# A change to a kernel

A Trainium2 kernel in Tile for eight cores. Each change is traced through the code before it is run; then its result is given, and at the end why.

## The inputs

From the reference program:

~~~python
kernel_name = 'mk_decoder_preln_d1_seqx_r8_404d3a'
~~~

The reference program's inputs, by name, type and shape, before any split over the cores:

~~~text
x: bfloat16 [4, 256, 256]
ctx_2048: bfloat16 [4, 256, 256]
L0_attn_w_qkv: bfloat16 [768, 256]
L0_attn_w_o: bfloat16 [256, 256]
L0_ffn_w1: bfloat16 [1024, 256]
L0_ffn_b1: bfloat16 [1024]
L0_ffn_w2: bfloat16 [256, 1024]
L0_ffn_b2: bfloat16 [256]
~~~

## The kernel

This version passes the check below.

~~~python
import numpy as np
import ml_dtypes
from concourse import mybir
import concourse.bass as bass
from concourse.libnrt import PhysicalAddress, get_dma_mask_from_physical, logical_to_physical_core_id
A = mybir.AluOpType
F = mybir.ActivationFunctionType
X = mybir.AxisListType.X
f32 = mybir.dt.float32
bf = mybir.dt.bfloat16
i32 = mybir.dt.int32
ET = mybir.EngineType
f16 = mybir.dt.float16
MAGIC = 1536.0
NEG = -1.0e9
SC32 = float(1.0 / np.sqrt(np.float32(32.0)))
RLO, RHI = 1.0e-19, 1.0e25
SAFE_BITS = int(np.float32(128 * 10).view(np.int32))
def input_shard_spec():
    return {
        "x": (("core_a", "core_b"), None, None),
        "ctx_2048": (("core_a", "core_b"), None, None),
    }
def kernel(tc, ins, outs):
    nc = tc.nc
    V, S, T, G, SP = nc.vector, nc.scalar, nc.tensor, nc.gpsimd, nc.sync
    x, ctx = ins["x"], ins["ctx_2048"]
    wqkv, wo = ins["L0_attn_w_qkv"], ins["L0_attn_w_o"]
    w1, b1, w2, b2 = ins["L0_ffn_w1"], ins["L0_ffn_b1"], ins["L0_ffn_w2"], ins["L0_ffn_b2"]
    out = outs[0]
    mb_np = np.zeros((2, 128, 256), np.float32)
    for h in range(2):
        for p in range(128):
            mb_np[h, p, (64 * h if p < 64 else 128 - 64 * h) + p + 1:] = NEG
    cn_np = np.zeros((2, 128, 672), np.float32)
    cn_np[:, :, 0:128] = mb_np[:, :, 0:128]
    for s in range(2):
        for u in range(2):
            c0 = 128 + 256 * u + 128 * s
            cn_np[:, :, c0:c0 + 128] = np.tile(mb_np[:, 64 * u + 32 * s:64 * u + 32 * s + 32, 128 * u:128 * u + 128], (1, 4, 1))
    cn_np[:, np.arange(128), 640 + np.arange(128) % 32] = 1.0
    cn_d = nc.inline_tensor(cn_np.astype(ml_dtypes.bfloat16), name="cn_d")
    mask_d = nc.inline_tensor(mb_np, name="mask_d")
    ce_np = np.zeros((128, 2, 259), np.float32)
    for mb in range(2):
        ce_np[:, mb, 2:258] = -1.0 / 256
        ce_np[np.arange(128), mb, 2 + 128 * mb + np.arange(128)] += 1.0
    ce_np[:, :, 258] = 1.0 / 256
    ce_d = nc.inline_tensor(ce_np.astype(ml_dtypes.bfloat16), name="ce_d")
    ef = np.array([np.sqrt(256e-11 / (1.0 + 1e-6)), 1e-5 * 16 * np.sqrt(1e-11)])
    ef_hi = ef.astype(ml_dtypes.bfloat16).astype(np.float64)
    ef_lo = (ef - ef_hi).astype(ml_dtypes.bfloat16).astype(np.float64)
    el = [float(np.float64(np.sqrt(256e-5)).astype(ml_dtypes.bfloat16))]
    el.append(np.sqrt(256e-5) - el[0])
    with (
        tc.tile_pool(name="c", bufs=1) as cp,
        tc.tile_pool(name="w", bufs=2) as wp,
        tc.tile_pool(name="pb", bufs=1, space=bass.MemoryType.PSUM) as pb,
        tc.tile_pool(name="pt", bufs=2, space=bass.MemoryType.PSUM) as pt,
    ):
        def bank(tag, name):
            return pb.tile([128, 512], f32, tag=tag, name=name)
        def tbank(tag, name):
            return pb.tile([128, 8, 128], bf, tag=tag, name=name)
        def hbank(tag, name):
            return pb.tile([128, 8, 128], f16, tag=tag, name=name)
        qv = lambda d, s: V.tensor_scalar(d, s, MAGIC, None, A.subtract)
        qs = lambda d, s: S.activation(d, s, F.Copy, bias=-MAGIC)
        cpv = lambda d, s: V.tensor_copy(d, s)
        cps = lambda d, s: S.activation(d, s, F.Copy)
        sgn = lambda d, s: S.activation(d, s, F.Sign)
        every = cp.tile([128, 6, 256], bf, name="every")
        prt = cp.tile([128, 256], bf, name="prt")
        mine = cp.tile([128, 256], bf, name="mine")
        with tc.manual_schedule():
            nhalf = cp.tile([128, 3], f32, name="nhalf")
            V.memset(nhalf[:, 0:1], -0.5)
            V.memset(nhalf[:, 1:2], 0.5)
            V.memset(nhalf[:, 2:3], 127.0)
            warm = cp.tile([128, 512], bf, name="warm")
            V.memset(warm[:], 0.0)
            dum = cp.tile([128, 1], f32, name="dum")
            ident_t = cp.tile([128, 128], bf, name="ident_t")
            ident = ident_t[:]
            G.memset(ident, 0.0)
            G.affine_select(out=ident, in_=ident, compare_op=A.not_equal, fill=1.0, base=0, pattern=[[-1, 128]], channel_multiplier=1)
            ident16 = cp.tile([128, 128], f16, name="ident16")
            G.tensor_copy(ident16[:], ident)
            ident127 = cp.tile([128, 128], bf, name="ident127")
            G.tensor_scalar(ident127[:], ident, 127.0, None, A.mult)
            xa = cp.tile([128, 2, 256], bf, name="xa")
            SP.dma_start(out=xa[:], in_=x[0, :, :].rearrange("(t p) d -> p t d", p=128))
            wq = cp.tile([128, 6, 256], bf, name="wq")
            for q, e0 in ((S, 0), (SP, 2), (SP, 4)):
                q.dma_start(out=wq[:, e0:e0 + 2, :], in_=wqkv[128 * e0:128 * e0 + 256, :].rearrange("(t p) d -> p t d", p=128))
            wot = cp.tile([128, 2, 256], bf, name="wot")
            SP.dma_start(out=wot[:], in_=wo[:, :].rearrange("(t p) d -> p t d", p=128))
            S.add_instruction(mybir.InstLoadActFuncSet(act_func_set_id=6, name=nc.get_next_instruction_name(), engine=ET.Activation))
            S.activation(dum[:], nhalf[:, 0:1], F.Exp)
            hv = V.partition_id() % 2
            hid = SP.partition_id() % 2
            cst = cp.tile([128, 672], bf, name="cst")
            SP.dma_start(out=cst[:], in_=cn_d[bass.ds(hid, 1), :, :].rearrange("o p k -> (o p) k"))
            xo = cp.tile([128, 256], bf, name="xo")
            cx = cp.tile([128, 256], bf, name="cx")
            def own_rows(q, idx, t, s):
                q.dma_start(out=t[0:64, :], in_=s[0, bass.ds(idx * 64, 64), :])
                q.dma_start(out=t[64:128, :], in_=s[0, bass.ds(192 - idx * 64, 64), :])
            cen_t = cp.tile([128, 2, 259], bf, name="cen_t")
            SP.dma_start(out=cen_t[:], in_=ce_d[:, :, :])
            w1t = cp.tile([128, 8, 256], bf, name="w1t")
            SP.dma_start(out=w1t[:], in_=w1[:, :].rearrange("(t p) d -> p t d", p=128))
            own_rows(SP, hid, xo, x)
            w2t = cp.tile([128, 2, 1024], bf, name="w2t")
            SP.dma_start(out=w2t[:], in_=w2[:, :].rearrange("(t p) d -> p t d", p=128))
            own_rows(SP, hid, cx, ctx)
            b1r = cp.tile([128, 1024], bf, name="b1r")
            b2b = cp.tile([128, 256], bf, name="b2b")
            maskb = cp.tile([128, 256], f32, name="maskb")
            wqTz = cp.tile([128, 2, 2, 2, 128], bf, name="wqTz")
            V.memset(wqTz[:], 0.0)
            oneb = cp.tile([128, 1], bf, name="oneb")
            V.memset(oneb[:], 1.0)
            Vs = cp.tile([128, 2, 8, 4, 16], bf, name="Vs")
            G.memset(Vs[:], 0.0)
            onesP = cp.tile([128, 4, 16], bf, name="onesP")
            G.memset(onesP[:], 0.0)
            G.memset(onesP[:, 0:4:3, :], 1.0)
            cxT = cp.tile([128, 2, 4, 33], bf, name="cxT")
            V.memset(cxT[:, :, :, 32:33], 1.0)
            z = cp.tile([128, 259], bf, name="z")
            zlo = cp.tile([128, 259], bf, name="zlo")
            for i in range(2):
                V.memset(z[:, i:i + 1], float(ef_hi[i]))
                V.memset(zlo[:, i:i + 1], float(ef_lo[i]))
            hh = cp.tile([128, 1029], f32, name="hh")
            V.memset(hh[:, 0:1], float(np.sqrt(1024e-6)))
            V.memset(hh[:, 1028:1029], float(1e-5 * 32 * 1e-3))
            E = cp.tile([128, 49, 64], bf, name="E")
            oneM = cp.tile([128, 128], bf, name="oneM")
            G.memset(oneM[:], 2.0 ** -18)
            epsr = cp.tile([128, 259], bf, name="epsr")
            G.memset(epsr[:], 0.0)
            for i in range(2):
                G.memset(epsr[32 * i:32 * i + 1, 0:1], float(el[i] * 2.0 ** 18))
            hl = cp.tile([128, 128], bf, name="hl")
            G.memset(hl[:], 0.0)
            G.memset(b1r[:], 0.0)
            SP.dma_start(out=b1r[0:1, :], in_=b1[:].unsqueeze(0))
            SP.dma_start(out=b2b[:], in_=b2[:].unsqueeze(0).broadcast_to((128, 256)))
            SP.dma_start(out=maskb[:], in_=mask_d[bass.ds(hid, 1), :, :].rearrange("o p k -> (o p) k"))
            def dummy(n, d):
                for i in range(n):
                    T.matmul(d[:], warm[:, 0:128], warm[:], start=True, stop=True)
            dummy(5, bank("s0", "dm"))
            st1 = cp.tile([128, 2, 9], f32, name="st1")
            for t in (st1[:, 0, :], st1[:, 1, :]):
                V.memset(t[:, 6:8], 0.0)
                V.memset(t[:, 8:9], 256e-5)
            mv1 = cp.tile([128, 2, 2], f32, name="mv1")
            rr = cp.tile([128, 2], f32, name="rr1")
            def rstd(dst, var, scale=1.0):
                lv = wp.tile([128, 2], f32, tag="lv", name="lv")
                n = dst.shape[1]
                S.activation(lv[:, 0:n], var, F.Ln, scale=scale)
                S.activation(dst, lv[:, 0:n], F.Exp, scale=-0.5)
            V.bn_stats(st1[:, 0, 0:6], xa[:, 0, :])
            V.bn_stats(st1[:, 1, 0:6], xa[:, 1, :])
            V.bn_aggr(mv1[:, 0, :], st1[:, 0, :])
            V.bn_aggr(mv1[:, 1, :], st1[:, 1, :])
            xm = cp.tile([128, 2, 256], bf, name="xm")
            for t in range(2):
                V.tensor_scalar(xm[:, t, :], xa[:, t, :], mv1[:, t, 0:1], None, A.subtract)
            lv1 = cp.tile([128, 2], f32, name="lv1")
            for t in range(2):
                S.activation(lv1[:, t:t + 1], mv1[:, t, 1:2], F.Ln)
            for t in range(2):
                S.activation(rr[:, t:t + 1], lv1[:, t:t + 1], F.Exp, scale=-0.5)
            wqT = cp.tile([128, 2, 4, 128], bf, name="wqT")
            def wtr(p, e0, split):
                v = p[:, 0:4, :].rearrange("p (d t) (i c) -> p d t i c", d=2, i=2)
                for i in range(2):
                    for dt in range(2):
                        T.transpose(v[:, dt, :, i, :] if split else p[:, 2 * dt + i, :], wq[:, e0 + i, 128 * dt:128 * dt + 128], ident)
            pqw = tbank("po", "pqw")
            pkw = pt.tile([128, 8, 128], bf, tag="pt", name="pkw")
            pxs = [tbank("mm", "pxl"), tbank("s3", "pxh")]
            wtr(pqw, 0, True)
            p4 = pqw[:, 0:4, :].rearrange("p (d e) (a b c) -> p d (e a) b c", d=2, b=2, c=16)
            for par in range(2):
                cps(wqTz[:, :, par, :, :].rearrange("p d e (a b c) -> p d (e a) b c", b=2, c=16)[:, :, :, par, :],
                    p4[:, :, :, par, :])
            wtr(pkw, 2, True)
            xn = cp.tile([128, 2, 256], bf, name="xn")
            for t in range(2):
                V.tensor_scalar(xn[:, t, :], xm[:, t, :], rr[:, t:t + 1], None, A.mult)
            cpv(wqT[:, :, 0:2, :], pkw[:, 0:4, :].rearrange("p (d e) c -> p d e c", d=2))
            for t in range(2):
                for dt in range(2):
                    T.transpose(pxs[t][:, dt, :], xn[:, t, 128 * dt:128 * dt + 128], ident)
            xnT = cp.tile([128, 2, 256], bf, name="xnT")
            xnTo = cp.tile([128, 2, 128], bf, name="xnTo")
            V.tensor_copy(xnTo[:, :, 0:64], pxs[0][:, 0:2, bass.ds(hv * 64, 64)])
            cps(xnT[:, :, 0:128], pxs[0][:, 0:2, :])
            V.tensor_copy(xnTo[:, :, 64:128], pxs[1][:, 0:2, bass.ds(64 - hv * 64, 64)])
            V.tensor_copy(xnT[:, :, 128:256], pxs[1][:, 0:2, :])
            pvw = tbank("s0", "pvw")
            wtr(pvw, 4, False)
            cpv(wqT[:, :, 2:4, :], pvw[:, 0:4, :].rearrange("p (d e) c -> p d e c", d=2))
            KT = cp.tile([128, 2, 256], bf, name="KT")
            QTz = cp.tile([128, 2, 2, 128], bf, name="QTz")
            def kmm(et, p, k0, k1):
                for dt in range(2):
                    T.matmul(p, wqT[:, dt, et, :], xnT[:, dt, k0:k1], start=dt == 0, stop=dt == 1)
            def qmm(et, pqs):
                for par in range(2):
                    for dt in range(2):
                        T.matmul(pqs[par], wqTz[:, dt, par, et, :], xnTo[:, dt, :], start=dt == 0, stop=dt == 1)
            def masks(sc, p, n, c, u, last=True):
                r0 = 32 * p
                for s in range(2):
                    T.matmul(sc.rearrange("p (h j r) -> p h j r", h=n, r=32)[:, :, s, :],
                             cst[r0:r0 + 32, 128 + 256 * u + 128 * s:256 + 256 * u + 128 * s],
                             cst[r0:r0 + 32, 640:672].unsqueeze(1).broadcast_to((32, n, 32)), start=False, stop=last and s == 1)
            def slo(sc, p, et, start, stop):
                r0 = 32 * p
                T.matmul(sc, KT[r0:r0 + 32, et, 0:128], QTz[r0:r0 + 32, et, :, :].rearrange("p a b -> p (a b)"), start=start, stop=stop)
            def exps(p, b0, n, sc):
                S.activation(E[:, 1 + 12 * p + b0:1 + 12 * p + b0 + n, :].rearrange("k b r -> k (b r)"), sc[:, 0:64 * n], F.Exp, scale=0.25)
            pq0 = [pt.tile([128, 512], f32, tag="pt", name="pq0"), bank("s2", "pq0b")]
            qmm(0, [t[:, 0:128] for t in pq0])
            cps(QTz[:, 0, 0, :], pq0[0][:, 0:128])
            cpv(QTz[:, 0, 1, :], pq0[1][:, 0:128])
            pk0 = pt.tile([128, 512], f32, tag="pt", name="pk0")
            kmm(0, pk0[:, 0:128], 0, 128)
            cps(KT[:, 0, 0:128], pk0[:, 0:128])
            pk1 = bank("po", "pk1")
            kmm(1, pk1[:, 0:256], 0, 256)
            cpv(KT[:, 1, :], pk1[:, 0:256])
            pq1 = bank("mm", "pq1")
            qmm(1, [pq1[:, 0:128], pq1[:, 128:256]])
            cpv(QTz[:, 1, :, :].rearrange("p a b -> p (a b)"), pq1[:, 0:256])
            for p in range(4):
                sc = bank("s%d" % p, "sc1")
                slo(sc[:, 0:256], p, 0, True, False)
                masks(sc[:, 0:256], p, 2, 128, 0)
                exps(p, 0, 4, sc)
            pkh = pt.tile([128, 512], f32, tag="pt", name="pkh")
            kmm(0, pkh[:, 0:128], 128, 256)
            cpv(KT[:, 0, 128:256], pkh[:, 0:128])
            woT = cp.tile([128, 2, 259], bf, name="woT")
            def wo_t(jt, pwo, cpy):
                for t in range(2):
                    T.matmul(pwo[:, 0:259], wot[:, t, 128 * jt:128 * jt + 128], cen_t[:, t, :], start=t == 0, stop=t == 1)
                cpy(woT[:, jt, :], pwo[:, 0:259])
            wo_t(0, pt.tile([128, 512], f32, tag="pt", name="pwo"), cpv)
            wab = cp.tile([128, 2, 2048], bf, name="wab")
            def absw(i, src, a=0, b=2048):
                V.tensor_scalar(wab[:, i, a:b].bitcast(i32), src[:, a:b].bitcast(i32), 0x7FFF7FFF, None, A.bitwise_and)
            def vmm(kt, pv):
                for dt in range(2):
                    T.matmul(pv[:, 0:256], xnT[:, dt, 128 * kt:128 * kt + 128],
                             wqT[:, dt, 2:4, :].rearrange("p a b -> p (a b)"), start=dt == 0, stop=dt == 1)
                V.tensor_copy(Vs[:, kt, :, 0:4:3, :], pv[:, 0:256].rearrange("p (a b d) -> p a b d", a=8, b=2))
            def second(p):
                r0 = 32 * p
                sc = bank(("mm", "s0", "s1", "s2")[p], "sc2")
                slo(sc[:, 0:256], p, 1, True, False)
                masks(sc[:, 0:256], p, 2, 128, 0, False)
                for et in range(2):
                    T.matmul(sc[:, 256 + 128 * et:384 + 128 * et], KT[r0:r0 + 32, et, 128:256],
                             QTz[r0:r0 + 32, et, :, 64:128], start=False, stop=False)
                masks(sc[:, 256:512], p, 4, 64, 1)
                if p < 3:
                    exps(p, 4, 8, sc)
                else:
                    exps(p, 4, 4, sc)
                    exps(p, 8, 4, sc[:, 256:512])
            second(0)
            second(1)
            absw(0, w1t[:].rearrange("p a b -> p (a b)"), 0, 1024)
            vmm(0, bank("po", "pv"))
            second(2)
            second(3)
            absw(0, w1t[:].rearrange("p a b -> p (a b)"), 1024, 2048)
            vmm(1, pt.tile([128, 512], f32, tag="pt", name="pv"))
            TINY = 2.0 ** -126
            cen127 = cp.tile([128, 2, 259], bf, name="cen127")
            G.tensor_scalar(cen127[:], cen_t[:], 127.0, None, A.mult)
            w1s = cp.tile([128, 4, 128], bf, name="w1s")
            G.tensor_scalar(w1s[:], w1t[:, 4:8, 0:128], -TINY, TINY, A.max, A.min)
            w2s = cp.tile([128, 2, 384], bf, name="w2s")
            G.tensor_scalar(w2s[:], w2t[:, :, 0:384], -TINY, TINY, A.max, A.min)
            w1T = cp.tile([128, 2, 8, 128], bf, name="w1T")
            w2T = cp.tile([128, 8, 2, 128], bf, name="w2T")
            def w1half(dt, n=8):
                p = pt.tile([128, 8, 128], bf, tag="pt", name="pw1")
                def tr(ts):
                    for t in ts:
                        T.transpose(p[:, t, :], w1t[:, t, 128 * dt:128 * dt + 128], ident)
                tr(range(n))
                return lambda: tr(range(n, 8)), lambda a=0, b=8: sgn(w1T[:, dt, a:b, :], p[:, a:b, :])
            def w1quart(p, t0, pre):
                for t in range(4):
                    T.transpose(p[:, t, :], w1s[:, t, :] if pre else w1t[:, t0 + t, 0:128], ident)
                if not pre:
                    sgn(w1T[:, 0, t0:t0 + 4, :], p[:, 0:4, :])
                return lambda: V.tensor_scalar(w1T[:, 0, t0:t0 + 4, :], p[:, 0:4, :], 1.0 / TINY, None, A.mult)
            def w2half(hh):
                p = pt.tile([128, 8, 128], bf, tag="pt", name="pw2")
                for o in range(4):
                    for t in range(2):
                        O = 4 * hh + o
                        T.transpose(p[:, 2 * o + t, :], (w2t if O > 2 else w2s)[:, t, 128 * O:128 * O + 128], ident)
                n = 3 if hh == 0 else 0
                d = w2T[:, 4 * hh:4 * hh + 4, :, :].rearrange("p a b c -> p (a b) c")
                if n:
                    V.tensor_scalar(d[:, 0:2 * n, :], p[:, 0:2 * n, :], 1.0 / TINY, None, A.mult)
                return lambda: sgn(d[:, 2 * n:8, :], p[:, 2 * n:8, :])
            wsum = cp.tile([128, 2], f32, name="wsum")
            wmean = cp.tile([128, 2], f32, name="wmean")
            wi = cp.tile([128, 2], f32, name="wi")
            def sumw(i, p, k):
                T.matmul(p[:, 0:128], oneM[:], wab[:, i, 128 * k:128 * k + 128], start=k == 0, stop=k == 15)
            rs = cp.tile([128, 2, 128], f32, name="rs")
            rc = cp.tile([128, 10], f32, name="rc")
            xoT = cp.tile([128, 2, 128], bf, name="xoT")
            cxaT = cp.tile([128, 2, 128], bf, name="cxaT")
            def av_mm(o, ones, gs, lo, ts, start, stop):
                jobs = [(g, t, b) for b in range(2) for t in ts for g in gs]
                for k, (g, t, b) in enumerate(jobs):
                    h, j, e0 = 8 * (g // 2) + 4 * t + 2 * (g % 2) + b, 2 * t + g % 2, 1 + 12 * g
                    w = onesP[:, 2 * b:2 * b + 2, :] if ones else Vs[:, 1 - lo, h // 2, 2 * b:2 * b + 2, :]
                    w = w.rearrange("p b d -> p (b d)")
                    e = E[:, e0 + 4 * t + 2 * b:e0 + 4 * t + 2 * b + 2, :] if lo else E[:, e0 + 8 + 2 * t + b, :].unsqueeze(1)
                    T.matmul(o[32 * j:32 * j + 32, 0 if lo else 64:128], w, e.rearrange("k b r -> k (b r)"),
                             start=start and b == 0, stop=stop and b == 1)
            def o_x(po, dt):
                T.matmul(po[:, 0:259], xoT[:, dt, :], cen_t[:, dt, :], start=dt == 0, stop=False)
            def o_eps(po):
                T.matmul(po[:, 0:259], oneM[:], epsr[:], start=False, stop=False)
            def o_mm(po, dt):
                T.matmul(po[:, 0:259], cxaT[:, dt, :], woT[:, dt, :], start=False, stop=dt == 1)
            wo_t(1, bank("po", "pwo"), cpv)
            pxo = pt.tile([128, 8, 128], bf, tag="pt", name="pxo")
            for dt in range(2):
                T.transpose(pxo[:, dt, :], xo[:, 128 * dt:128 * dt + 128], ident)
            den = [bank("mm", "den"), bank("s0", "den")]
            num = [bank("s3", "num"), bank("s1", "num")]
            for ones, o in ((True, den[0]), (False, num[0])):
                av_mm(o, ones, (0, 1), True, (0, 1), True, False)
                av_mm(o, ones, (0, 1), False, (0, 1), False, True)
            cpv(xoT[:], pxo[:, 0:2, :])
            def normT(dt):
                S.activation(den[dt][:, 128:256], den[dt][:, 0:128], F.Ln)
                S.activation(rs[:, dt, :], den[dt][:, 128:256], F.Exp, scale=-1.0)
                V.tensor_tensor(cxaT[:, dt, :], num[dt][:, 0:128], rs[:, dt, :], A.mult)
            normT(0)
            for ones, o in ((True, den[1]), (False, num[1])):
                av_mm(o, ones, (2,), True, (0, 1), True, False)
                av_mm(o, ones, (2,), False, (0, 1), False, True)
                av_mm(o, ones, (3,), True, (0,), True, False)
                av_mm(o, ones, (3,), True, (1,), True, False)
                av_mm(o, ones, (3,), False, (1, 0), False, True)
            normT(1)
            w1quart(pt.tile([128, 8, 128], bf, tag="pt", name="pw1q"), 0, False)
            po = bank("po", "po")
            for dt in range(2):
                o_x(po, dt)
            o_eps(po)
            o_mm(po, 0)
            o_mm(po, 1)
            pcc = tbank("mm", "pcc")
            for nb in range(2):
                T.transpose(pcc[:, nb, :], cx[:, 128 * nb:128 * nb + 128], ident)
            V.tensor_reduce(rc[:, 8:9], rs[:].rearrange("p a b -> p (a b)"), X, A.max)
            cpv(cxT[:, :, :, 0:32], pcc[:, 0:2, :].rearrange("p n (g c) -> p n g c", g=4))
            pq1 = pt.tile([128, 8, 128], bf, tag="pt", name="pw1q")
            cxr = cp.tile([128, 256], bf, name="cxr")
            def ln2(po, first):
                r = wp.tile([128, 1], f32, tag="r", name="r")
                va = wp.tile([128, 1], f32, tag="va", name="va")
                sq = wp.tile([128, 258], bf, tag="sq", name="sq")
                S.activation(sq[:], po[:, 0:258], F.Square, accum_out=va[:])
                if first:
                    rstd(r[:], va[:], 1.0 / 256)
                else:
                    vm = wp.tile([128, 1], f32, tag="vm", name="vm")
                    V.tensor_scalar(vm[:], va[:], 1.0 / 256, None, A.mult)
                    G.tensor_tensor(r[:], vm[:], nhalf[:, 0:1], A.pow)
                V.tensor_copy(z[:, 2:259], po[:, 2:259])
                for nb in range(2):
                    V.tensor_scalar(cxr[:, 128 * nb:128 * nb + 128], cx[:, 128 * nb:128 * nb + 128], r[:], None, A.mult)
                if first:
                    sgq()
                V.tensor_tensor(zlo[:, 2:259], po[:, 2:259], z[:, 2:259], A.subtract)
            sg1 = w1half(1)[1]
            sgq = w1quart(pq1, 4, True)
            ln2(po, True)
            sg1(0, 6)
            absw(1, w2t[:].rearrange("p a b -> p (a b)"))
            V.tensor_reduce(rc[:, 9:10], rs[:].rearrange("p a b -> p (a b)"), X, A.min)
            EX = cp.tile([128, 4, 2, 256], bf, name="EX")
            xr = cp.tile([128, 2, 4, 32], bf, name="xr")
            scx = []
            for g in (1, 2, 3, 0):
                scx.append((g, bank("s%d" % g, "scx")))
            scx0 = bank("mm", "scx0")
            for nb in range(2):
                for g, sc in scx:
                    r0 = 32 * g
                    T.matmul(scx0[:, 0:256] if (g, nb) == (1, 0) else sc[:, 256 * nb:256 * nb + 256], cxr[r0:r0 + 32, 128 * nb:128 * nb + 128], z[r0:r0 + 32, 2:258],
                             start=True, stop=True)
            sg2a = w2half(0)
            pws = bank("mm", "pws")
            for k in range(3):
                sumw(0, pws, k)
            def cen(k):
                pc = bank(("s1", "s2", "s0")[k], "pc")
                n = 130 if k == 2 else 259
                for i, t in enumerate((z, zlo)):
                    T.matmul(pc[:, 0:n], (ident127 if k else ident_t)[:], t[:, 0:n], start=i == 0, stop=False)
                return pc
            def xadd(k, pc):
                n = 130 if k == 2 else 259
                for mb in range(2):
                    T.matmul(pc[:, 0:n], xr[:, mb, :, :].rearrange("p g c -> p (g c)"), (cen127 if k else cen_t)[:, mb, 0:n], start=False, stop=mb == 1)
            pcs, rxs = [], []
            for i, (g, sc) in enumerate(scx):
                ex = EX[:, g, :, :].rearrange("p a b -> p (a b)")
                for c0, c1 in (((0, 256), (256, 512)) if i == 0 else ((0, 512),)):
                    S.activation(ex[:, c0:c1], (scx0 if (i, c0, c1) == (0, 0, 256) else sc)[:, c0:c1], F.Exp, scale=SC32)
                if i in (0, 3):
                    n = 3 if i == 0 else 1
                    rxs.append(bank("po" if i == 0 else "s3", "prx")[:, 0:66 * n].rearrange("p (m j c) -> p m j c", m=2, j=n))
                for mb in range(2):
                    for nb in range(2):
                        T.matmul(rxs[-1][:, mb, i % 3, :], EX[:, g, nb, 128 * mb:128 * mb + 128], cxT[:, nb, g, :],
                                 start=nb == 0, stop=nb == 1)
                if i > 1:
                    n, g0 = (3, 1) if i == 2 else (1, 0)
                    rcx = rc[:, 0:6] if i == 2 else rc[:, 6:8]
                    rcx = rcx.rearrange("p (m j) -> p m j", m=2)
                    V.reciprocal(rcx, rxs[-1][:, :, :, 32])
                    for m0, m1 in (((0, 2),) if i == 2 else ((0, 1), (1, 2))):
                        V.tensor_tensor(xr[:, m0:m1, g0:g0 + n, :], rxs[-1][:, m0:m1, :, 0:32],
                                        rcx[:, m0:m1, :].unsqueeze(3).broadcast_to((128, m1 - m0, n, 32)), A.mult)
                if i in (0, 3):
                    pcs.append(cen((0, 1, 1, 2)[i]))
                if i == 2:
                    pcs.append(cen(1))
                for k in ((3,), range(4, 8), (8,), range(9, 16))[i]:
                    sumw(0, pws, k)
            S.activation(dum[:], EX[:, 0, 1, 255:256], F.Gelu)
            sg1(6, 8)
            cl = cp.tile([128, 10], f32, name="cl")
            eq = cp.tile([128, 10], bf, name="eq")
            G.tensor_scalar(cl[:], rc[:], RLO, RHI, A.max, A.min)
            V.tensor_reduce(wsum[:, 0:1], pws[:, 0:128], X, A.add)
            V.tensor_tensor(eq[:], cl[:], rc[:], A.is_equal)
            for k, pc in enumerate(pcs):
                xadd(k, pc)
            pw = bank("s3", "pw")
            T.matmul(pw[0:1, 0:10], oneb[:], eq[:], start=True, stop=True)
            fl0 = cp.tile([1, 10], f32, name="fl0")
            fl = cp.tile([1, 1], f32, name="fl")
            sg2 = w2half(1)
            rvs = []
            def ffn(pcs, first):
                pca, pcb, pcc = pcs
                am = wp.tile([128, 1], f32, tag="am", name="am")
                V.tensor_reduce(am[:], pca[:, 1:258], X, A.max, apply_absolute_value=True)
                vs = wp.tile([128, 1], f32, tag="vs", name="vs")
                sq = wp.tile([128, 258], bf, tag="sq", name="sq")
                S.activation(sq[:], pcb[:, 0:258], F.Square, scale=float(np.sqrt(1.0 + 1e-6)), accum_out=vs[:])
                r = wp.tile([128, 1], f32, tag="qr", name="qr")
                see = wp.tile([128, 2], f32, tag="see", name="see")
                if first:
                    V.reciprocal(wi[:, 0:1], wsum[:, 0:1])
                V.tensor_copy(see[:, 0:1], pcc[:, 128:129])
                V.reciprocal(r[:], am[:])
                sd = wp.tile([128, 1], f32, tag="sd", name="sd")
                G.tensor_tensor(sd[:], vs[:], nhalf[:, 1:2], A.pow)
                xq = wp.tile([128, 256], f16, tag="xq", name="xq")
                rw = wp.tile([128, 1], f32, tag="rw", name="rw")
                V.tensor_scalar(xq[:, 0:128], pcc[:, 2:130], r[:], MAGIC, A.mult, A.add)
                S.activation(xq[:, 128:256], pcb[:, 130:258], F.Copy, scale=r[:], bias=MAGIC)
                V.tensor_tensor(rw[:], r[:], wi[:, 0:1], A.mult)
                V.tensor_copy(see[:, 1:2], rw[:])
                if first:
                    S.activation(fl0[:], pw[0:1, 0:10], F.Copy, accum_out=fl[:])
                    sg2a()
                    sg2()
                ia = wp.tile([128, 1], f32, tag="ia", name="ia")
                a1 = wp.tile([128, 1], f32, tag="a1", name="a1")
                V.tensor_tensor(hl[:, 0:1], sd[:], rw[:], A.mult)
                p = [hbank("mm", "pxq"), hbank("s2", "pxq")]
                for dt in range(2):
                    T.transpose(p[dt][:, 0, :], xq[:, 128 * dt:128 * dt + 128], ident16[:])
                xqT = wp.tile([128, 2, 128], bf, tag="xqT", name="xqT")
                qv(xqT[:, 0, :], p[0][:, 0, :])
                qv(xqT[:, 1, :], p[1][:, 0, :])
                V.tensor_tensor(ia[:], sd[:], rw[:], A.mult)
                hlT = wp.tile([128, 128], bf, tag="hlT", name="hlT")
                hs = wp.tile([128, 1024], f32, tag="hs", name="hs")
                hsq = wp.tile([128, 1025], bf, tag="hsq", name="hsq")
                ss = wp.tile([128, 1], f32, tag="ss", name="ss")
                phs = [bank(b, "ph") for b in ("po", "s2", "mm")]
                chunks = ((0, 256), (256, 512), (512, 768), (768, 1024))
                def ff1(c, dt):
                    c0, c1 = chunks[c]
                    T.matmul(phs[c][:, 0:c1 - c0], xqT[:, dt, :], w1T[:, dt, :, :].rearrange("p a b -> p (a b)")[:, c0:c1],
                             start=dt == 0, stop=False)
                ph2 = tbank("s3", "ph2")
                T.transpose(ph2[:, 0, :], hl[:], ident)
                cpv(hlT[:], ph2[:, 0, :])
                V.reciprocal(a1[:], ia[:])
                phs.append(bank("s3", "ph"))
                ff1(0, 0)
                ff1(0, 1)
                ff1(1, 0)
                for c in range(4):
                    if c > 1:
                        ff1(c, 0)
                    if c > 0:
                        ff1(c, 1)
                    T.matmul(phs[c][:, 0:chunks[c][1] - chunks[c][0]], hlT[:], b1r[:, slice(*chunks[c])], start=False, stop=True)
                m2 = wp.tile([128, 1], f32, tag="m2", name="m2")
                V.tensor_copy(m2[:], pca[:, 258:259])
                xb = wp.tile([128, 256], f32, tag="xb", name="xb")
                V.scalar_tensor_tensor(xb[:], pca[:, 2:258], m2[:], b2b[:], A.add, A.add)
                for c, (c0, c1) in enumerate(chunks):
                    S.activation(hh[:, 1 + c0:1 + c1], phs[c][:, 0:c1 - c0], F.Gelu, scale=a1[:])
                    G.tensor_scalar(hs[:, c0:c1], hh[:, 1 + c0:1 + c1], 127.0, 1.0, A.mult, A.mult)
                    if c < 3:
                        V.tensor_reduce(hh[:, 1025 + c:1026 + c], hh[:, 1 + c0:1 + c1], X, A.max, apply_absolute_value=True)
                    if first and c == 1:
                        rvs.append(nc.values_load(fl[:].bitcast(i32), engines=(ET.PE, ET.Activation, ET.DVE, ET.Pool),
                                                  skip_runtime_bounds_check_because="any bit pattern is only compared with a constant"))
                if first:
                    pws2 = bank("s1", "pws2")
                    for k in range(16):
                        sumw(1, pws2, k)
                S.activation(hsq[:], hh[:, 0:1025], F.Square, accum_out=ss[:])
                seen = wp.tile([128, 2], f32, tag="seen", name="seen")
                V.tensor_copy(seen[:, 0:1], hh[:, 1024:1025])
                am2 = wp.tile([128, 1], f32, tag="am2", name="am2")
                V.tensor_reduce(am2[:], hh[:, 769:1029], X, A.max, apply_absolute_value=True)
                V.tensor_copy(seen[:, 1:2], hs[:, 511:512])
                r = wp.tile([128, 1], f32, tag="qr", name="qr")
                V.reciprocal(r[:], am2[:])
                hq = wp.tile([128, 1024], f16, tag="hq", name="hq")
                hqT = wp.tile([128, 8, 128], bf, tag="hqT", name="hqT")
                for c, e in enumerate((V, V, G)):
                    e.tensor_scalar(hq[:, 256 * c:256 * c + 256], hs[:, 256 * c:256 * c + 256], r[:], MAGIC, A.mult, A.add)
                S.activation(hq[:, 768:1024], hs[:, 768:1024], F.Copy, scale=r[:], bias=MAGIC)
                if first:
                    S.activation(hsq[:, 0:128], pws2[:, 0:128], F.Copy, scale=1.0 / 127, accum_out=wmean[:, 1:2])
                py = [bank("s3", "py0"), bank("mm", "py1")]
                gs = (((0, 1), qv, hbank("s0", "phqa")), ((2, 3), qv, hbank("po", "phqb")),
                      ((4, 5), qv, pt.tile([128, 8, 128], f16, tag="pt", name="phqd")), ((6, 7), qs, hbank("s2", "phqc")))
                cols = ((0, 128), (128, 256))
                for os, cpy, p in gs:
                    for i, o in enumerate(os):
                        T.transpose(p[:, i, :], hq[:, 128 * o:128 * o + 128], ident16[:])
                    cpy(hqT[:, os[0]:os[-1] + 1, :].rearrange("p a b -> p (a b)"), p[:, 0:len(os), :].rearrange("p a b -> p (a b)"))
                for pair in (gs[0:1], gs[1:2], gs[2:4]):
                    for t, (c0, c1) in enumerate(cols):
                        for o in [o for os, _, _ in pair for o in os]:
                            T.matmul(py[t][:, 0:c1 - c0], hqT[:, o, :],
                                     w2T[:, o, :, :].rearrange("p a b -> p (a b)")[:, c0:c1], start=o == 0, stop=o == 7)
                g2 = wp.tile([128, 1], f32, tag="g2", name="g2")
                G.tensor_tensor(g2[:], ss[:], nhalf[:, 0:1], A.pow)
                a2 = wp.tile([128, 1], f32, tag="a2", name="a2")
                V.tensor_scalar(a2[:], am2[:], g2[:], 1e-5, A.mult, A.max)
                V.tensor_tensor(a2[:], a2[:], wmean[:, 1:2], A.mult)
                for t, (c0, c1) in enumerate(cols):
                    V.scalar_tensor_tensor(mine[:, c0:c1], py[t][:, 0:c1 - c0], a2[:], xb[:, c0:c1], A.mult, A.add)
            ffn(pcs, True)
        with tc.If(rvs[0] < SAFE_BITS):
            cxf = wp.tile([128, 256], bf, tag="cxf", name="cxf")
            for h in range(16):
                et, p, par = (h % 8) // 4, 2 * (h // 8) + (h % 4) // 2, h % 2
                r0 = 32 * p
                sc = bank("s%d" % p, "sc")
                T.matmul(sc[:, 0:256], QTz[r0:r0 + 32, et, par, :], KT[r0:r0 + 32, et, :], start=True, stop=True)
                sm = wp.tile([128, 256], f32, tag="sm", name="sm")
                V.scalar_tensor_tensor(sm[:], sc[:, 0:256], 0.25, maskb[:], A.mult, A.add)
                nm = wp.tile([128, 1], f32, tag="nm", name="nm")
                V.tensor_reduce(nm[:], sm[:], X, A.max, negate=True)
                e = wp.tile([128, 256], bf, tag="e", name="e")
                su = wp.tile([128, 1], f32, tag="su", name="su")
                S.activation(e[:], sm[:], F.Exp, bias=nm[:], accum_out=su[:])
                rc1 = wp.tile([128, 1], f32, tag="rc", name="rc1")
                V.reciprocal(rc1[:], su[:])
                eT = wp.tile([128, 2, 128], bf, tag="eT", name="eT")
                pe = pt.tile([128, 8, 128], bf, tag="pt", name="pe")
                for kt in range(2):
                    T.transpose(pe[:, kt, :], e[:, 128 * kt:128 * kt + 128], ident)
                cpv(eT[:], pe[:, 0:2, :])
                o = bank("mm", "o")
                for kt in range(2):
                    T.matmul(o[:, 0:16], eT[:, kt, :], Vs[:, kt, h // 2, 3 * (h % 2), :], start=kt == 0, stop=kt == 1)
                V.tensor_scalar(cxf[:, 16 * h:16 * h + 16], o[:, 0:16], rc1[:], None, A.mult)
            po = bank("po", "pof")
            for dt in range(2):
                o_x(po, dt)
            o_eps(po)
            for dt in range(2):
                pf = tbank("s0", "pf")
                T.transpose(pf[:, 0, :], cxf[:, 128 * dt:128 * dt + 128], ident)
                cpv(cxaT[:, dt, :], pf[:, 0, :])
                o_mm(po, dt)
            ln2(po, False)
            for g in range(4):
                r0 = 32 * g
                for mb in range(2):
                    sc = bank("s%d" % g, "sc")
                    T.matmul(sc[:, 0:256], z[r0:r0 + 32, 2 + 128 * mb:130 + 128 * mb], cxr[r0:r0 + 32, :], start=True, stop=True)
                    nm = wp.tile([128, 1], f32, tag="nm", name="nm")
                    V.tensor_reduce(nm[:], sc[:, 0:256], X, A.max, negate=True)
                    nms = wp.tile([128, 1], f32, tag="nms", name="nms")
                    V.tensor_scalar(nms[:], nm[:], SC32, None, A.mult)
                    e = wp.tile([128, 256], bf, tag="e", name="e")
                    su = wp.tile([128, 1], f32, tag="su", name="su")
                    S.activation(e[:], sc[:, 0:256], F.Exp, bias=nms[:], scale=SC32, accum_out=su[:])
                    rc1 = wp.tile([128, 1], f32, tag="rc", name="rc1")
                    V.reciprocal(rc1[:], su[:])
                    eT = wp.tile([128, 2, 128], bf, tag="eT", name="eT")
                    pe = pt.tile([128, 8, 128], bf, tag="pt", name="pe")
                    for nb in range(2):
                        T.transpose(pe[:, nb, :], e[:, 128 * nb:128 * nb + 128], ident)
                    cpv(eT[:], pe[:, 0:2, :])
                    o = bank("mm", "o")
                    for nb in range(2):
                        T.matmul(o[:, 0:32], eT[:, nb, :], cxT[:, nb, g, 0:32], start=nb == 0, stop=nb == 1)
                    V.tensor_scalar(xr[:, mb, g, :], o[:, 0:32], rc1[:], None, A.mult)
            pcs = [cen(k) for k in range(3)]
            for k, pc in enumerate(pcs):
                xadd(k, pc)
            ffn(pcs, False)
        with tc.collective(replica_groups=[list(range(8))], shared_outs=[every[:], prt[:]], sems=1) as cc:
            (recv,) = cc.sems
            for arm in tc.SwitchCoreId([ET.Pool, ET.SP], n=256):
                rank = arm.logical % 8
                if rank == 0:
                    total = 0
                    for r in range(1, 8):
                        src = logical_to_physical_core_id(arm.logical + r, arm.node_id_4, trn_type="TRN2")
                        total += (1 if r == 1 else 2) * bin(get_dma_mask_from_physical(src, int(arm) % 128)).count("1")
                    cc.wait_entry_barrier(synchronizes=[every[:], prt[:]])
                    cc.wait_inc(recv, total, acquire=[every[:], prt[:]])
                    rows = out[:, :, :].rearrange("b (u p) d -> p (b u) d", u=2)
                    for u in range(2):
                        SP.dma_start(out=rows[64 * u:64 * u + 64, u, :], in_=mine[64 * u:64 * u + 64, :])
                    SP.dma_start(out=rows[:, 2:8, :], in_=every[:])
                    SP.dma_start(out=out[0, 64:192, :], in_=prt[:])
                else:
                    dst = logical_to_physical_core_id(arm.logical - rank, arm.node_id_4, trn_type="TRN2")
                    pa0 = PhysicalAddress.from_phys(dst, node_id=arm.node_id_4)
                    mask = get_dma_mask_from_physical(int(arm) % 128, dst)
                    h = rank % 2
                    if rank == 1:
                        parts = [(prt[:], mine[:])]
                    else:
                        parts = [(every[64 * (u ^ h):64 * (u ^ h) + 64, rank - h - 2 + u, :], mine[64 * u:64 * u + 64, :]) for u in range(2)]
                    for dst_ap, src_ap in parts:
                        cc.remote_dma(dst_ap, src_ap, remote_sem=recv, pid=pa0.pnc, routing_id=pa0.rid, dma_engine_mask=mask)
~~~

## The check

Each version is built for the chip and then run in the instruction-level simulator with its race detector on. The run must end, and the outputs must be finite and agree with the reference within bounds. A version can fail by a data race, a semaphore race, a deadlock, NaN or inf, wrong values, a read of memory that it has not written, or a refusal by the build. The simulator fills memory that was never written with NaN and refuses most reads of bytes that still belong to an earlier tile. Tile gives a tile its slot at its first write; tiles of one tag take their slots in the order in which the code first writes them, while other ready work may be reordered; a deadlock over slots is found when the kernel is built.

## Change 1, to the kernel above

~~~diff
--- before.py
+++ after.py
@@ -58,12 +58,15 @@
         tc.tile_pool(name="pb", bufs=1, space=bass.MemoryType.PSUM) as pb,
         tc.tile_pool(name="pt", bufs=2, space=bass.MemoryType.PSUM) as pt,
     ):
+        live = {}
+        def over(tag, dt):
+            return live[tag][:].bitcast(dt).rearrange("p (a b) -> p a b", b=128)
         def bank(tag, name):
-            return pb.tile([128, 512], f32, tag=tag, name=name)
+            return live[tag] if tag in live else pb.tile([128, 512], f32, tag=tag, name=name)
         def tbank(tag, name):
-            return pb.tile([128, 8, 128], bf, tag=tag, name=name)
+            return over(tag, bf) if tag in live else pb.tile([128, 8, 128], bf, tag=tag, name=name)
         def hbank(tag, name):
-            return pb.tile([128, 8, 128], f16, tag=tag, name=name)
+            return over(tag, f16) if tag in live else pb.tile([128, 8, 128], f16, tag=tag, name=name)
         qv = lambda d, s: V.tensor_scalar(d, s, MAGIC, None, A.subtract)
         qs = lambda d, s: S.activation(d, s, F.Copy, bias=-MAGIC)
         cpv = lambda d, s: V.tensor_copy(d, s)
@@ -557,6 +560,7 @@
                 if first:
                     S.activation(hsq[:, 0:128], pws2[:, 0:128], F.Copy, scale=1.0 / 127, accum_out=wmean[:, 1:2])
                 py = [bank("s3", "py0"), bank("mm", "py1")]
+                live.update(s3=py[0], mm=py[1])
                 gs = (((0, 1), qv, hbank("s0", "phqa")), ((2, 3), qv, hbank("po", "phqb")),
                       ((4, 5), qv, pt.tile([128, 8, 128], f16, tag="pt", name="phqd")), ((6, 7), qs, hbank("s2", "phqc")))
                 cols = ((0, 128), (128, 256))
@@ -572,12 +576,14 @@
                 g2 = wp.tile([128, 1], f32, tag="g2", name="g2")
                 G.tensor_tensor(g2[:], ss[:], nhalf[:, 0:1], A.pow)
                 a2 = wp.tile([128, 1], f32, tag="a2", name="a2")
-                V.tensor_scalar(a2[:], am2[:], g2[:], 1e-5, A.mult, A.max)
-                V.tensor_tensor(a2[:], a2[:], wmean[:, 1:2], A.mult)
-                for t, (c0, c1) in enumerate(cols):
-                    V.scalar_tensor_tensor(mine[:, c0:c1], py[t][:, 0:c1 - c0], a2[:], xb[:, c0:c1], A.mult, A.add)
-            ffn(pcs, True)
-        with tc.If(rvs[0] < SAFE_BITS):
+                G.tensor_scalar(a2[:], am2[:], g2[:], 1e-5, A.mult, A.max)
+                G.tensor_tensor(a2[:], a2[:], wmean[:, 1:2], A.mult)
+                def last():
+                    for t, (c0, c1) in enumerate(cols):
+                        V.scalar_tensor_tensor(mine[:, c0:c1], py[t][:, 0:c1 - c0], a2[:], xb[:, c0:c1], A.mult, A.add)
+                return last
+            last = ffn(pcs, True)
+        with tc.If(rvs[0] < SAFE_BITS) as unsafe:
             cxf = wp.tile([128, 256], bf, tag="cxf", name="cxf")
             for h in range(16):
                 et, p, par = (h % 8) // 4, 2 * (h // 8) + (h % 4) // 2, h % 2
@@ -638,7 +644,9 @@
             pcs = [cen(k) for k in range(3)]
             for k, pc in enumerate(pcs):
                 xadd(k, pc)
-            ffn(pcs, False)
+            ffn(pcs, False)()
+        with unsafe.Else():
+            last()
         with tc.collective(replica_groups=[list(range(8))], shared_outs=[every[:], prt[:]], sems=1) as cc:
             (recv,) = cc.sems
             for arm in tc.SwitchCoreId([ET.Pool, ET.SP], n=256):
~~~

### Trace

1. The hunks in order.
   - `live = {}` and `over(tag, dt)`: a registry of PSUM tiles, and a view of a registered tile recast to a 16-bit dtype.
   - `bank`, `tbank`, `hbank`: they return the registered tile or its view when the tag is in `live`, else a new tile from `pb` (one slot per tag).
   - `live.update(s3=py[0], mm=py[1])`: tags `s3` and `mm`, set inside `ffn`.
   - The two `a2` instructions move from Vector to Pool; operands `am2`, `g2`, `wmean`, `a2`, all SBUF.
   - The two writes of `mine` move into a returned closure `last`; `last = ffn(pcs, True)`.
   - `tc.If(...) as unsafe`; the If body ends in `ffn(pcs, False)()`; a new `Else` runs `last()`.

2. Which calls see a filled `live`? In the first `ffn`, `hbank("mm","pxq")`, the `mm` bank of `phs`, `tbank("s3","ph2")` and `phs.append(bank("s3","ph"))` all run before the update, so they take new tiles. Then `py` takes new tiles from `s3` and `mm`, and the update follows. The remaining calls there are `hbank("s0")`, `hbank("po")`, a `pt` tile and `hbank("s2")`, none registered. The main path therefore allocates exactly as it did.

3. Could the longer life of `py` deadlock a one-slot tag? `py[0]` and `py[1]` now live until the Else. A new `s3` or `mm` tile in the If would wait for a release that comes later. The If body asks for `bank("s%d" % p)` with p=0..3, `bank("mm","o")`, `bank("po","pof")`, `tbank("s0","pf")`, the four score banks, `cen` on s1, s2, s0, and the second `ffn`. Every request for `s3` or `mm` goes through one of the three helpers and returns the live tile. No `pb.tile` call bypasses them, so no allocation waits on the Else.

4. Shapes of the views. A `[128,512]` f32 tile is 2048 bytes per partition; recast to f16 or bf16 it is `[128,1024]`, and `b=128` gives a=8, so `[128,8,128]`. The users index `p[dt][:, 0, :]` and `ph2[:, 0, :]`, which fit an access pattern as well as a tile. The transposes keep input dtypes: `xq` is f16 into the f16 view, `hl` is bf16 into the bf16 view. The 128 two-byte outputs start at byte 0 with unit step, an even count, so each pair fills an aligned word.

5. Is reuse inside the If ordered? For `mm`: at h=0 two matmuls write `o[:, 0:16]`, Vector scales it, and h=1 writes again, a write-after-read inside one tile that is tracked. Head h=15 is the same. In the second `ffn`, `pxq` goes to `mm` and `qv` reads it before `ff1(2, 0)` writes the bank; Gelu reads it at c=2 before `py[1]` starts. For `s3`: first use is h=10 (p = 2*1 + 2//2 = 3), then the g=3 scores, `ph2`, the `ph` chunk for c=3, and `py[0]`. Each reader precedes the next writer in program order on the same tile. Every accumulation group begins with `start=True`, and these groups do not overlap in one bank.

6. Could two PE row tiles meet in bank `s3`? The first `py[0]` uses all 128 rows and h=10 uses rows 96 to 127 of the same bank with no new-slot wait. Between them stand ten heads: each head's exp needs its scores, the PE transpose needs that exp, and `o` on `mm` needs Vector's previous read. The Trainium skill states the collision for two TensorE writes from different row tiles of one tiling mode, and a matmul on all 128 rows and one on 32 rows are not in one mode. Later changes of row tile in `s3` have a Vector read between them. The question closes.

7. Are the Pool operands legal? `G.tensor_scalar(a2[:], am2[:], g2[:], 1e-5, A.mult, A.max)` has SBUF data, a `[128,1]` pointer scalar and an immediate; the form matches `hq` with `r[:]` on Pool. `A.max` already runs on Pool for `cl`. `G.tensor_tensor` multiplies `a2` by `wmean[:, 1:2]`, both SBUF f32. No operand is PSUM, which the Trainium skill forbids for this engine. `g2` is written by the preceding Pool instruction and `a2` by the one before its reuse; each Q7 core handles its own 16 partitions, so no core reads another's output. `am2` comes from Vector and `wmean` from Scalar; Tile supplies those waits. The arithmetic is the same fp32 expression.

8. Does the closure still hold the right buffers? The first `last` captures its own `py`, `a2`, `xb`, `cols`. Between its definition and the Else, the If traces a second `ffn`, which allocates one `a2` and one `xb`; those tags have two slots each, so the second takes the other slot. The captured tiles keep their bytes and cause no slot cycle. `py` is the same object in both closures, but the If overwrites it only when taken, and then the Else does not run.

9. Which branch runs, and is `mine` always written? `fl` sums 128*10 = 1280 for sane ranges, so the bits equal `SAFE_BITS` and the strict `<` is false. The Else runs and writes columns 0:128 and 128:256 of `mine`, all 256. Otherwise the If's `ffn(pcs, False)()` calls its returned closure and writes the same columns. The trailing `()` is present. Either way `mine` is complete before the collective reads it.

10. Control form. `with unsafe.Else():` follows its If directly, as the form requires. Both Else instructions are on Vector, and `rvs` was loaded on PE, Activation, DVE and Pool. The data they read were written before the If: `py` by PE, `a2` by Pool, `xb` by Vector. In program order `py` also has writers in the untaken If. Tile already had to let the collective depend on `mine` writes in an untaken If. The printed lines show no handling of an Else beyond its form.

11. Operand check in the Else: one PSUM tensor input `py[t][:, 0:128]`, one SBUF tensor `xb`, and an SBUF pointer scalar `a2`. That satisfies the one-PSUM-input rule, and all start at partition 0. The output is the bf16 SBUF tile `mine`.

12. Weighing: no fault was found in allocation, aliasing, operands or branch coverage. The riskiest new access is the Else's read of `py` across the branch; `live.update(s3=py[0], mm=py[1])` closes its slot hazard, and exclusive branches protect its contents. What remains is the builder's treatment of dependencies across If and Else. The forecast is that the version passes.

Verdict before the run: it passes the check (chance of passing: 83 in 100).

### Result

The version passed the check.

## Why change 1 passed

A near version deadlocked:

~~~text
concourse.bass_interp.DeadlockException: Deadlock detected!
Tile sc_932 (needed by I-933, InstMatmult from kernel.py::588) is waiting for a slot of tag 's2' of pool 'pb' (bufs=1); all of that tag's slots are held by sc_912.
Tile sc_952 (needed by I-953, InstMatmult from kernel.py::588) is waiting for a slot of tag 's3' of pool 'pb' (bufs=1); all of that tag's slots are held by py0_710.
Tile o_768 (needed by I-769, InstMatmult from kernel.py::605) is waiting for a slot of tag 'mm' of pool 'pb' (bufs=1); all of that tag's slots are held by py1_711.
[cut]
~~~

From that version to this one:

~~~diff
--- before.py
+++ after.py
@@ -59,10 +59,13 @@
         tc.tile_pool(name="pt", bufs=2, space=bass.MemoryType.PSUM) as pt,
     ):
+        live = {}
+        def over(tag, dt):
+            return live[tag][:].bitcast(dt).rearrange("p (a b) -> p a b", b=128)
         def bank(tag, name):
-            return pb.tile([128, 512], f32, tag=tag, name=name)
+            return live[tag] if tag in live else pb.tile([128, 512], f32, tag=tag, name=name)
         def tbank(tag, name):
-            return pb.tile([128, 8, 128], bf, tag=tag, name=name)
+            return over(tag, bf) if tag in live else pb.tile([128, 8, 128], bf, tag=tag, name=name)
         def hbank(tag, name):
-            return pb.tile([128, 8, 128], f16, tag=tag, name=name)
+            return over(tag, f16) if tag in live else pb.tile([128, 8, 128], f16, tag=tag, name=name)
         qv = lambda d, s: V.tensor_scalar(d, s, MAGIC, None, A.subtract)
         qs = lambda d, s: S.activation(d, s, F.Copy, bias=-MAGIC)
@@ -558,4 +561,5 @@
                     S.activation(hsq[:, 0:128], pws2[:, 0:128], F.Copy, scale=1.0 / 127, accum_out=wmean[:, 1:2])
                 py = [bank("s3", "py0"), bank("mm", "py1")]
+                live.update(s3=py[0], mm=py[1])
                 gs = (((0, 1), qv, hbank("s0", "phqa")), ((2, 3), qv, hbank("po", "phqb")),
                       ((4, 5), qv, pt.tile([128, 8, 128], f16, tag="pt", name="phqd")), ((6, 7), qs, hbank("s2", "phqc")))
~~~

The easiest place to break was slot supply for the `s3` and `mm` tags, each with one slot (`bufs=1`). `last()` in the Else reads `py`, and the Else is traced after the If body. Both `py` tiles therefore stay held across that body, which itself needs those tags for the head scores, `bank("mm", "o")`, the `s3` score bank and the second `ffn`.

`live.update(s3=py[0], mm=py[1])` with `live[tag] if tag in live` makes every such request return the held tile, or a view from `over`, so no new slot is asked for. Rewriting `py` inside the If costs nothing: the Else runs only when the If does not.

The near version lacks exactly these lines. Its message names `sc_952` waiting for `s3`, held by `py0_710`, and `o_768` waiting for `mm`, held by `py1_711`. The `s2` line is likely a consequence: `sc_912`'s Vector read likely queues behind work that needs `o_768`.

The deciding rule: a tile keeps its slot until all its accessors are done, and a one-slot tag serves no later tile until then. It is given by Tile's release rule and shown by the message. The failure is found at build, so nothing reaches a chip; the passing version on a chip is not run.

The trace in hindsight. The forecast was right. Step 3 decided it: `py` lives until the Else, and every `s3` or `mm` request in the If goes through the three helpers. Steps 5 and 8 support it with the reuse order and the two-slot `a2` and `xb` tags. Recounted: h=10 gives p=3, the `over` view is `[128,8,128]`, and 128*10 = 1280. Step 6 goes too far: the score matmul of h=10 depends on no earlier head, and in the near version's message `sc_912`, the first `s2` score of the If (h=8), already holds its slot while `o_768` of h=0 still waits. The ten heads therefore need not separate h=10 from the first `py[0]`; what stands of step 6 is that the two are not in one mode. Step 10 rested on how the builder treats dependencies across If and Else, which the printed lines do not show; the pass shows that the build accepts both arms, and settles the rest in the simulator only for the arm that ran. Step 7's exact arithmetic agreement on Pool is settled only within the check's bounds.

To carry over. When a read of a PSUM tile is moved past an If body into its Else, list every tile of the same one-slot tag first written inside that body, and confirm that each reuses the held tile instead of asking for a new slot.
